# A change to a kernel

A Trainium2 kernel in raw Bass. Each change is traced through the code before it is run; then its result is given, and at the end why.

## The inputs

From the reference program:

~~~python
kernel_name = 'mk_decoder_preln_d4_seqx_r8_38d19d'
~~~

The reference program's inputs, by name, type and shape:

~~~text
x: float32 [32, 64, 256]
ctx_2048: float32 [32, 64, 256]
mask_Bx1xSxS_fk0: float32 [32, 1, 64, 64]
L0_attn_Wq: float32 [256, 256]
L0_attn_bq: float32 [256]
L0_attn_Wk: float32 [256, 256]
L0_attn_bk: float32 [256]
L0_attn_Wv: float32 [256, 256]
L0_attn_bv: float32 [256]
L0_attn_Wo: float32 [256, 256]
L0_attn_bo: float32 [256]
L0_xattn_w: float32 [256]
L0_xattn_u: float32 [256]
L0_ffn_w_gate: float32 [1024, 256]
L0_ffn_w_up: float32 [1024, 256]
L0_ffn_w_down: float32 [256, 1024]
L1_attn_wq: float32 [256, 256]
L1_attn_wk: float32 [256, 64]
L1_attn_wv: float32 [256, 64]
L1_attn_wo: float32 [256, 256]
L1_xattn_Wq: float32 [256, 256]
L1_xattn_Wg: float32 [256, 256]
L1_xattn_bg: float32 [256]
L1_xattn_Wkv: float32 [512, 256]
L1_xattn_Wo: float32 [256, 256]
L1_ffn_w1: float32 [704, 256]
L1_ffn_w2: float32 [704, 256]
L1_ffn_w3: float32 [256, 704]
L2_attn_Win: float32 [1024, 256]
L2_attn_Wconv: float32 [512, 1, 4]
L2_attn_bconv: float32 [512]
L2_attn_Wx: float32 [160, 512]
L2_attn_Wdt: float32 [512, 128]
L2_attn_bdt: float32 [512]
L2_attn_Wout: float32 [256, 512]
L2_attn_A_log: float32 [512, 16]
L2_attn_D: float32 [512]
L2_xattn_Wq: float32 [256, 256]
L2_xattn_Wk: float32 [256, 256]
L2_xattn_Wv: float32 [256, 256]
L2_xattn_Wo: float32 [256, 256]
L2_xattn_gate: float32 [1, 32, 1, 1]
L2_ffn_gate_W_packed: int32 [2048, 128]
L2_ffn_gate_scales: float32 [2048, 8]
L2_ffn_up_W_packed: int32 [2048, 128]
L2_ffn_up_scales: float32 [2048, 8]
L2_ffn_down_W_packed: int32 [256, 1024]
L2_ffn_down_scales: float32 [256, 64]
L3_attn_Wqkv: float32 [8192, 256]
L3_attn_Wz: float32 [4096, 256]
L3_attn_Wb: float32 [32, 256]
L3_attn_Wa: float32 [32, 256]
L3_attn_conv_w: float32 [8192, 4]
L3_attn_dt_bias: float32 [32]
L3_attn_A_log: float32 [32]
L3_attn_norm_w: float32 [128]
L3_attn_Wout: float32 [256, 4096]
L3_xattn_decay: float32 []
L3_xattn_W_in: float32 [256, 256]
L3_xattn_b_in: float32 [256]
L3_xattn_W_out: float32 [256, 256]
L3_xattn_b_out: float32 [256]
L3_xattn_gamma: float32 [256]
L3_xattn_beta: float32 [256]
L3_ffn_gate_w: float32 [256, 32]
L3_ffn_wg: float32 [32, 256, 96]
L3_ffn_wu: float32 [32, 256, 96]
L3_ffn_wd: float32 [32, 96, 256]
L3_ffn_sg: float32 [256, 192]
L3_ffn_su: float32 [256, 192]
L3_ffn_sd: float32 [192, 256]
~~~

## The kernel

This version passes the check below. Parts that the changes do not touch are left out, as marked.

~~~python
from contextlib import ExitStack
import numpy as np
import concourse.bass as bass
from concourse import mybir
F32 = mybir.dt.float32
BF16 = mybir.dt.bfloat16
I32 = mybir.dt.int32
ALU = mybir.AluOpType
ACT = mybir.ActivationFunctionType
AX = mybir.AxisListType
P = 128
B, S, D = 32, 64, 256
TOK = B * S
NT = TOK // P
BPT = P // S
DC = D // P
CH = 512
NCH = TOK // CH
TPC = CH // P
# ... lines 20 to 30 left out
class Scope:
    def __init__(self, nc, g, ctx, tag):
        self.nc, self.g, self.ctx, self.tag = nc, g, ctx, tag
    def sb(self, name, shape, dt=F32):
        return self.ctx.enter_context(self.nc.sbuf_tensor(f"{self.tag}_{name}", shape, dt))
    def ps(self, name, shape, dt=F32):
        return self.ctx.enter_context(self.nc.psum_tensor(f"{self.tag}_{name}", shape, dt))
    def sem(self, *names):
        s = [self.ctx.enter_context(self.nc.semaphore(f"{self.tag}_{n}")) for n in names]
        self.ctx.callback(self.retire, s)
        return s[0] if len(s) == 1 else s
# ... lines 42 to 64 left out
def layer_norm(nc, g, tag, step=1, turned=True, early=None):
# ... lines 66 to 68 left out
    with ExitStack() as ctx:
# ... lines 70 to 79 left out
        with nc.Block() as block:
# ... lines 81 to 173 left out
            def _(pe):
                for i in range(NCH if turned else 0):
                    pe.wait_ge(xd_ready, n0 + i + 1)
                    pe.wait_ge(xa_ready, n0 + i + 1)
                    for c in range(DC):
                        for j in range(TPC):
                            src = g.XN[:, i * TPC + j, c * P:(c + 1) * P] if step == 1 else g.XN[:, i * TPC + j, c::2]
                            mm = pe.transpose(pt[:, i, c, j * P:(j + 1) * P], src, g.ident[:, :])
                        mm.then_inc(t0_ready if c == 0 else t1_ready, 1)
def attention(nc, g, tag, norm, w, hd, scale, rope=False, bias=False, mask_dram=None, gate=None):
    H = D // hd
    R = 32 // hd
    PP = R // 2
    SW = DC * R * S
# ... lines 188 to 192 left out
    with ExitStack() as ctx:
# ... lines 194 to 247 left out
        def take(eng, sem, n=1):
# ... lines 249 to 251 left out
        def schedule(first, tile):
            first()
            for t in range(NT):
                tile(t, t % 2, min(3, NT - 1 - t), t > 0)
        with nc.Block() as block:
            @block.gpsimd
            def _(pool):
# ... lines 259 to 266 left out
                def keys(k, p):
                    take(pool, akeys_ready if p else keys_ready)
                    src = akT[:, :, :] if p else qkT[k][:, 2:4, :]
                    dst = ke[p][k % len(ke[p])]
# ... lines 271 to 430 left out
            def _(act):
# ... lines 432 to 448 left out
                def values(p):
                    take(act, v_ready)
                    act.sem_inc(xs_free, 1)
                    for u in range(2):
                        half = slice(u * S, (u + 1) * S)
                        for pp in range(PP):
                            j = (2 * pp + u) * hd
                            dst = ve[p][half, pp, :, :].rearrange("p b (m d) -> p (b m) d", d=32)[:, :, j:j + hd]
                            src = pm[half, 0:D].rearrange("p (m q d) -> p m q d", q=PP, d=hd)[:, :, pp, :]
# ... lines 458 to 506 left out
            def _(dve):
# ... lines 508 to 518 left out
                def turned(par, k):
                    if not rope:
                        return
                    take(dve, qk_ready)
                    t, bank = (t1, t2)[k], (pm[:, :], ptr[:, 0, :])[k]
                    if bias:
                        for c in range(4):
                            dve.scalar_tensor_tensor(rows(t[:, c, :]), rows(bank[:, c * P:(c + 1) * P]),
                                                     bcol[:, 4 * k + c:4 * k + c + 1], bcm(cs[:, k, :], BPT), ALU.add, ALU.mult)
                    else:
                        dve.tensor_tensor(rows(flat(t[:, :, :])), rows(bank), bcm(cs[:, k, :], 4 * BPT), ALU.mult)
                    dve.drain().then_inc(rot_free if k else pm_free, 1)
                    if k:
                        dve.tensor_tensor(qkT[par][:, :, :], t1[:, :, :], t2[:, :, :], ALU.add)
                        dve.drain().then_inc(keys_ready, 1)
                        dve.sem_inc(qT_ready, 1)
                def softmax(i, par, p, between=None):
                    take(dve, sc_ready)
                    src, dst = heads(psc[:, :, 0:SW]), heads(sc[par][:, :, :])
                    nh = DC * R
                    if p == 0:
# ... lines 540 to 546 left out
                        src = dst
# ... lines 548 to 625 left out
def l0_xattn(nc, g, a):
    with ExitStack() as ctx:
# ... lines 628 to 651 left out
        with nc.Block() as block:
# ... lines 653 to 711 left out
            def _(act):
# ... lines 713 to 725 left out
                def reciprocals(c):
# ... lines 727 to 729 left out
                    act.activation(om[c][:, :], om[c][:, :], ACT.Exp, scale=-1.0).then_inc(rcp_ready, 1)
# ... lines 731 to 758 left out
def bit_ffn(nc, g, tag, norm, wg_d, wu_d, wd_d, hidden, add_eps):
    HP = -(-hidden // (2 * P)) * 2 * P
    HC, HW = HP // P, HP // 2
    with ExitStack() as ctx:
        s = Scope(nc, g, ctx, tag)
        wf = [s.sb(f"wf{k}", [P, DC * HP]) for k in range(3)]
        w_loaded = [s.sem(f"w{k}_loaded") for k in range(3)]
# ... lines 766 to 768 left out
        layer_norm(nc, g, norm, turned=False, early=early)
# ... lines 770 to 791 left out
        ph = s.ps("ph", [P, HP], BF16)
        px = s.ps("px", [P, D], BF16)
        py = s.ps("py", [P, D])
        pw = s.ps("pw", [P, 4])
        (asum_ready, total_ready, winv_ready, wq_ready, wd_scaled, ix_ready, xr_ready, xq_ready, px_ready, xqT_ready, gate_ready,
         up_ready, e_ready, h_ready, ih_ready, hs_ready, hq_ready, ph_ready, hqT_ready, y_ready, y_added) = s.sem(
# ... lines 798 to 809 left out
        with nc.Block() as block:
            @block.vector
            def _(dve):
# ... lines 813 to 819 left out
                def product(t):
                    dve.wait_ge(e_ready, t + 1)
                    dve.wait_ge(up_ready, t + 1)
                    hv = h[t % 2][:, :].rearrange("p (a b) -> p a b", a=2)
                    ev = e[t % 2][:, :].rearrange("p (a b) -> p a b", a=2)
                    dve.scalar_tensor_tensor(hv, pu[:, :, 0:HW], gs[:, 1, t:t + 1], ev, ALU.mult, ALU.mult).then_inc(h_ready, 1)
# ... lines 826 to 836 left out
                def add(t):
                    dve.wait_ge(y_ready, t + 1)
                    x = tile_of(g.X, t)
                    dve.scalar_tensor_tensor(x, py[:, :], ys[:, t:t + 1], x, ALU.mult, ALU.add).then_inc(y_added, 1)
# ... lines 841 to 876 left out
            def _(act):
                act.preload_act_table_set("silu_and_others")
                def scaled_x(t):
                    act.activation(xr[:, t, :], g.XN[:, t, :], ACT.Copy, scale=ix[:, t:t + 1]).then_inc(xr_ready, 1)
                def turned_x(t):
# ... lines 882 to 884 left out
                    act.activation(xqT[t % 2][:, :], px[:, :], ACT.Copy).then_inc(xqT_ready, 1)
                def silu(t):
# ... lines 887 to 889 left out
                    act.activation(e[t % 2][:, :].rearrange("p (a b) -> p a b", a=2), pg[:, :, 0:HW], ACT.Silu,
                                   scale=gs[:, 0, t:t + 1]).then_inc(e_ready, 1)
                def scaled_h(t):
                    act.wait_ge(ih_ready, t + 1)
                    act.activation(h[t % 2][:, :], h[t % 2][:, :], ACT.Copy, scale=ih[:, t:t + 1]).then_inc(hs_ready, 1)
                def turned_h(t):
# ... lines 896 to 898 left out
                    act.activation(hqT[t % 2][:, :], ph[:, :], ACT.Copy).then_inc(hqT_ready, 1)
# ... lines 900 to 904 left out
                act.activation(wf[2][:, :], wf[2][:, :], ACT.Copy, scale=winv[:, 2:3]).then_inc(wd_scaled, 1)
# ... lines 906 to 986 left out
def l1_xattn(nc, g, a):
    EPS = 1e-6
    with ExitStack() as ctx:
# ... lines 990 to 994 left out
        w_loaded = s.sem("w_loaded")
        loads = [(wq, "lin_wq"), (wg, "lin_wg"), (wkv, "lin_wkv"), (bg, "lin_bg"), (same, "lin_same"), (wo, "lin_wo")]
        nl = 16 * len(loads)
        def early(sp):
            for dst, n in loads:
                sp.dma_start(dst[tuple(slice(None) for _ in dst.shape)], a[n]).then_inc(w_loaded, 16)
# ... lines 1001 to 1014 left out
        py = s.ps("py", [P, 2, D])
        (bg_ready, ones_ready, job_ready, fe_ready, f_ready, v_ready, eg_ready, ks_ready, kvm_ready, a_ready,
         den_ready, rc_ready, o_ready, y_ready, y_added) = s.sem(
            "bg_ready", "ones_ready", "job_ready", "fe_ready", "f_ready", "v_ready", "eg_ready", "ks_ready",
            "kvm_ready", "a_ready", "den_ready", "rc_ready", "o_ready", "y_ready", "y_added")
        pr_free = [s.sem(f"pr{k}_free") for k in range(3)]
# ... lines 1021 to 1024 left out
        with nc.Block() as block:
# ... lines 1026 to 1031 left out
            def _(pe):
                pe.wait_ge(w_loaded, nl)
                def job(n, kind, c):
# ... lines 1035 to 1059 left out
                def attend(n, c):
                    if c == 0:
                        pe.wait_ge(kvm_ready, TPC * (n + 1))
                    if 2 * n + c:
                        pe.wait_ge(o_ready, 2 * n + c)
# ... lines 1065 to 1070 left out
                def project(n, h):
                    if h == 0:
                        pe.wait_ge(o_ready, 2 * n + 2)
# ... lines 1074 to 1080 left out
                for n in range(NCH + 1):
# ... lines 1082 to 1098 left out
                    if new:
                        job(n, "K", 2)
# ... lines 1101 to 1103 left out
                    if new:
                        job(n, "K", 3)
# ... lines 1106 to 1108 left out
            def _(act):
                act.wait_ge(bg_ready, 1)
                act.wait_ge(ones_ready, 1)
                def job(n, kind, c):
                    i = turn[n, (kind, c)]
                    bank = pr[i % 3]
                    act.wait_ge(job_ready, i + 1)
                    if kind == "G":
                        act.activation(eg[n % 2][:, c, :], bank[:, :], ACT.Exp, bias=bg[:, c:c + 1], scale=-1.0).then_inc(eg_ready, 1)
                        act.drain().then_inc(pr_free[i % 3], 1)
                        return
                    f = feature(n, (kind, c))
                    w = CH if kind == "Q" else D
# ... lines 1122 to 1125 left out
                    if kind == "K":
# ... lines 1127 to 1129 left out
                        act.activation(vb[t % 3][:, :, 0:P], bank[:, D:2 * D].rearrange("p (c d) -> p c d", c=DC), ACT.Copy).then_inc(v_ready, 1)
                    act.drain().then_inc(pr_free[i % 3], 1)
                def inverse(n, c):
# ... lines 1133 to 1136 left out
                    act.activation(rc[c][:, :], rc[c][:, :], ACT.Exp, scale=-1.0).then_inc(rc_ready, 1)
                for n in range(NCH + 1):
                    new, old = n < NCH, n >= 1
                    if new:
                        job(n, "Q", 0)
                        job(n, "Q", 1)
                        job(n, "G", 0)
                    if old:
                        inverse(n - 1, 0)
                    if new:
                        job(n, "G", 1)
                        job(n, "K", 0)
                    if old:
                        inverse(n - 1, 1)
                    if new:
                        job(n, "K", 1)
                        job(n, "K", 2)
                        job(n, "K", 3)
            @block.vector
            def _(dve):
                dve.wait_ge(w_loaded, nl)
                dve.tensor_scalar(bg[:, :], bg[:, :], -1.0, None, ALU.mult).then_inc(bg_ready, 1)
                def features(n, kind, c):
                    f = feature(n, (kind, c))
                    w = CH if kind == "Q" else D
                    dst = qT[n % 2][:, c, :] if kind == "Q" else kk[(n * TPC + c) % 3][:, :]
                    dve.wait_ge(fe_ready, f + 1)
                    dve.scalar_tensor_tensor(dst, fe[f % 3][:, 0:w], 1.0, fr[f % 3][:, 0:w], ALU.min, ALU.add).then_inc(f_ready, 1)
# ... lines 1165 to 1177 left out
                def divide(n, c):
                    dve.wait_ge(rc_ready, 2 * n + c + 1)
                    dve.tensor_tensor(oT[n % 2][:, c, :], pn[:, :], rc[c][:, :], ALU.mult).then_inc(o_ready, 1)
                def add(n, h):
                    dve.wait_ge(y_ready, 2 * n + h + 1)
                    t = n * TPC + 2 * h
                    dve.tensor_tensor(g.X[:, t:t + 2, :], g.X[:, t:t + 2, :], py[:, :, :], ALU.add).then_inc(y_added, 1)
# ... lines 1185 to 1210 left out
                        add(n - 1, 1)
                    if new:
                        features(n, "K", 3)
                        mask(n, 2)
                        mask(n, 3)
def l2_attn(nc, g, a):
# ... lines 1217 to 1223 stand in the diff
        win = s.sb("win", [P, DC, 2 * DI])
        wx = s.sb("wx", [P, IC, R + 2 * N])
        wdt = s.sb("wdt", [P, DI])
        wout = s.sb("wout", [P, IC, D])
        al = s.sb("al", [P, N, IC])
        vec = s.sb("vec", [P, K + 4, IC])
        w_loaded = s.sem("w_loaded")
        loads = [(win, "ssm_win"), (wx, "ssm_wx"), (wdt, "ssm_wdt"), (wout, "ssm_wout"), (al, "ssm_al"), (vec, "ssm_vec")]
        nl = 16 * len(loads)
        def early(sp):
            for dst, n in loads:
                sp.dma_start(dst[tuple(slice(None) for _ in dst.shape)], a[n]).then_inc(w_loaded, 16)
        layer_norm(nc, g, "2a", early=early)
        hs = [s.sb(f"hs{k}", [P, IC, CH]) for k in range(2)]
        zs = [s.sb(f"zs{k}", [P, IC, CH]) for k in range(2)]
        dtu = [s.sb(f"dtu{k}", [P, IC, CH]) for k in range(2)]
        xn = g.XN[:, :, :].rearrange("p a b -> p (a b)").rearrange("p (k c t) -> p k c t", k=2, c=IC)
        dt = [xn[:, k, :, :] for k in range(2)]
        acc = s.sb("acc", [P, IC, CH])
# ... lines 1243 to 1254 stand in the diff
        py = s.ps("py", [P, 2, CH])
        da = s.ps("da", [P, 2, CH])
        ph = s.ps("ph", [P, 2, CH])
# ... lines 1258 to 1274 stand in the diff
        def jobs_at(q, j):
            if j[0] == "Y":
                return None if q else (0, ("Z", j[1]))
            if j[0] == "O":
                return (q - 1, j) if q else (0, later[j])
            if j[0] == "S" or q + 1 < NQ:
                return q + 1, j
        order = [(0, j) for j in ahead if j[0] != "S"]
        for q in range(NQ):
            for j in sorted(AT, key=AT.get):
# ... lines 1285 to 1287 left out
        turn = {key: i for i, key in enumerate(order)}
        def bank(q, j):
            i = turn[q, j]
            return pp[:, i % 2, :], pp_free[i % 2], i // 2
        def split(u):
# ... lines 1293 to 1307 stand in the diff
            for u in range(NU):
                q, at = u // (IC * N), u % (IC * N)
                for j in sorted(AT, key=AT.get):
                    if jobs_at(q, j) and AT[j] + after.get(jobs_at(q, j)[1][0], 0) == at:
# ... lines 1312 to 1318 stand in the diff
                skip(2 * (2 * NQ - 1) + cc)
            for j in (("O", 0), ("O", 1)):
                job(NQ - 1, j)
        with nc.Block() as block:
            @block.sync
            def _(sp):
                def store(q):
                    sp.wait_ge(bc_ready, q + 1)
                    for w in range(2):
                        sp.dma_start(bct[q % 2][:, w, :], bcs[w * N:(w + 1) * N, :]).then_inc(bc_stored, 16)
                store(0)
                for i in range(NU // 2):
                    q, n = i // (2 * N), i % N
                    if i % (2 * N) == 20 and q + 1 < NQ:
                        store(q + 1)
                    if i % (2 * N) == 0:
# ... lines 1335 to 1342 stand in the diff
            @block.tensor
            def _(pe):
                pe.wait_ge(w_loaded, nl)
                def job(q, j):
                    kind, c = j
                    if kind == "S":
                        return
                    out, free, uses = bank(q, j)
                    xt = g.XT[:, :, q * CH:(q + 1) * CH]
                    if uses:
                        pe.wait_ge(free, uses)
                    if kind in "HZ":
                        oc = c if kind == "H" else IC + c
                        for kc in range(DC):
                            mm = pe.matmul(out, win[:, kc, oc * P:(oc + 1) * P], xt[:, kc, :], start=kc == 0, stop=kc == DC - 1)
                        mm.then_inc(raw_ready if kind == "H" else z_ready, 1)
                    elif kind == "X":
                        cs = slice(0, R) if c == 0 else slice(R, R + 2 * N)
                        for kc in range(IC):
# ... lines 1362 to 1367 stand in the diff
                    else:
                        if c == 0:
                            pe.wait_ge(yz_ready, IC * (q + 1))
                        for k in range(2):
                            t = (2 * c + k) * P
# ... lines 1373 to 1390 stand in the diff
                act.wait_ge(w_loaded, nl)
                act.activation(al[:, :, :], al[:, :, :], ACT.Exp).then_inc(a_exp, 1)
                def decay(u):
                    k, n, cc = split(u)
                    q, c = k // 2, k % 2 * 2 + cc
                    act.activation(nb(factor(u))[:, :, 1:S], nb(dt[q % 2][:, c, :])[:, :, 1:S], ACT.Exp,
                                   scale=al[:, n, c:c + 1]).then_inc(da_ready, 1)
                def job(q, j):
                    kind, c = j
                    if kind == "H":
                        out, free, uses = bank(q, j)
                        act.wait_ge(raw_ready, q * IC + c + 1)
                        act.activation(acc[:, c, :], out, ACT.Copy, scale=tap(K - 1, c)).then_inc(tap_ready, 1)
                    elif kind == "S":
                        if q:
                            for n in range(NDX):
                                decay((q - 1) * IC * N + silu_at + n)
                        act.preload_act_table_set("silu_and_others")
                        if q:
                            act.activation(zs[(q - 1) % 2][:, :, :], zs[(q - 1) % 2][:, :, :], ACT.Silu).then_inc(zs_ready, 1)
                        if q < NQ:
                            if q >= 2:
                                act.wait_ge(skip_done, IC * (q - 1))
# ... lines 1414 to 1417 left out
                    elif kind == "X":
                        out, free, uses = bank(q, j)
                        act.wait_ge(x_ready, 2 * q + c + 1)
                        if c == 0:
                            act.activation(dtin[:, :], out, ACT.Copy).then_inc(dtin_ready, 1)
# ... lines 1423 to 1429 stand in the diff
                        act.wait_ge(m_ready, q * IC + c + 1)
                        act.activation(sa[:, c % 2, :], out, ACT.Abs, bias=tap(K + 2, c))
                        act.drain().then_inc(free, 1)
                        act.activation(sa[:, c % 2, :], sa[:, c % 2, :], ACT.Exp, scale=-1.0)
                        act.drain()
                        act.activation(sa[:, c % 2, :], sa[:, c % 2, :], ACT.Ln, bias=g.ones[:, 0:1]).then_inc(sp_ready, 1)
                    elif kind == "Z":
                        out, free, uses = bank(q, j)
                        act.wait_ge(z_ready, q * IC + c + 1)
                        if q >= 2:
                            act.wait_ge(yz_ready, IC * (q - 1))
# ... lines 1441 to 1447 stand in the diff
                        act.wait_ge(a_exp, 2)
                    if n == 0:
                        act.wait_ge(dt_ready, q * IC + c + 1)
                    if apart(u):
                        return
# ... lines 1453 to 1459 stand in the diff
                    kind, c = j
                    if kind == "D" and q * IC + c >= 2:
                        pool.wait_ge(sp_ready, q * IC + c + 1)
                        pool.tensor_tensor(dt[q % 2][:, c, :], mm0[:, c % 2, :], sa[:, c % 2, :], ALU.add).then_inc(dt_ready, 1)
                        pool.drain()
                        pool.tensor_tensor(dtu[q % 2][:, c, :], dt[q % 2][:, c, :], hs[q % 2][:, c, :], ALU.mult)
                        pool.drain()
                def gated(t):
                    q, c = t // IC, t % IC
                    pool.wait_ge(zs_ready, q + 1)
                    pool.wait_ge(skip_done, t + 1)
                    pool.tensor_tensor(yy[:, c, :], yy[:, c, :], zs[q % 2][:, c, :], ALU.mult).then_inc(yz_ready, 1)
                def product(u):
                    if u < 0 or not pooled(u):
                        return
                    m = pool_count[u] - 1
                    pool.wait_ge(scan_done, u + 1)
                    if m >= 2:
                        pool.wait_ge(add_done, by_pool[m - 2] + 1)
                    pool.tensor_tensor(hp[m % 2][:, :], hb[m % 2][:, :], bcn[u // 2 % NB][:, 1, :], ALU.mult).then_inc(hp_ready, 1)
                def unit(u):
                    k, n, cc = split(u)
                    q, c, i = k // 2, k % 2 * 2 + cc, u // 2
                    if u < 2:
# ... lines 1484 to 1496 stand in the diff
                dve.wait_ge(w_loaded, nl)
                dve.wait_ge(a_exp, 1)
                dve.tensor_scalar(flat(al[:, :, :]), flat(al[:, :, :]), -1.0, None, ALU.mult)
                for k in range(2):
                    dve.memset(nb(da[:, k, :])[:, :, 0:1], 0.0)
                for k in range(NDX):
                    dve.memset(nb(dx[:, k, :])[:, :, 0:1], 0.0)
                dve.drain().then_inc(a_exp, 1)
                def job(q, j):
                    kind, c = j
                    if kind == "H":
                        out, free, uses = bank(q, j)
                        dve.wait_ge(tap_ready, q * IC + c + 1)
                        dst, src = nb(acc[:, c, :]), nb(out)
                        for k in range(1, K):
                            dve.scalar_tensor_tensor(dst[:, :, k:S], src[:, :, 0:S - k], tap(K - 1 - k, c), dst[:, :, k:S], ALU.mult, ALU.add)
                            last = dve.drain()
                        last.then_inc(conv_ready, 1)
                        dve.sem_inc(free, 1)
                    elif kind == "D":
                        out, free, uses = bank(q, j)
                        dve.wait_ge(d_ready, q * IC + c + 1)
                        if q * IC + c >= 2:
                            dve.wait_ge(dt_ready, q * IC + c - 1)
                        dve.tensor_scalar(mm0[:, c % 2, :], out, tap(K + 2, c), 0.0, ALU.add, ALU.max).then_inc(m_ready, 1)
                        if q * IC + c < 2:
                            dve.wait_ge(sp_ready, c + 1)
                            dve.drain()
                            dve.tensor_tensor(dt[q][:, c, :], mm0[:, c, :], sa[:, c, :], ALU.add).then_inc(dt_ready, 1)
                            dve.drain()
                            dve.tensor_tensor(dtu[q][:, c, :], dt[q][:, c, :], hs[q][:, c, :], ALU.mult).then_inc(dtu_ready, 1)
                    elif kind == "O":
                        out, free, uses = bank(q, j)
                        dve.wait_ge(o_ready, 2 * q + c + 1)
                        x0 = q * TPC + 2 * c
                        xv = g.X[:, x0:x0 + 2, :]
                        dve.tensor_tensor(xv, xv, out.rearrange("p (k d) -> p k d", d=D), ALU.add).then_inc(free, 1)
                def skip(t):
# ... lines 1535 to 1558 stand in the diff
    NBLK = H // BW
    W1 = 2 * NW * BW
    with ExitStack() as ctx:
        s = Scope(nc, g, ctx, "nv")
        w = s.sb("w", [P, NBLK, 2, NW, BW])
        pk = [s.sb(f"pk{k}", [P, NW, BW], I32) for k in range(2)]
        scl = [s.sb(f"scl{k}", [P, NW, BW]) for k in range(2)]
        pk0_loaded, pk1_loaded = s.sem("pk0_loaded", "pk1_loaded")
# ... lines 1567 to 1585 left out
        py = s.ps("py", [P, 2, DC, CH])
        (code_ready, cst_ready, part_ready, sign_ready, scaled, w_ready, g_ready, u_ready, sq_ready, z_ready, th_ready,
         done, sum_done, yt_ready, tt_ready) = s.sem(
            "code_ready", "cst_ready", "part_ready", "sign_ready", "scaled", "w_ready", "g_ready", "u_ready", "sq_ready",
# ... lines 1590 to 1595 left out
        before = [sum(u < k for u in units) for k in range(len(items) + 1)]
        turns = [k - before[k] for k in range(len(items) + 1)]
        flat3 = lambda t: t.rearrange("p a b c -> p (a b c)")
        with nc.Block() as block:
            @block.sync
            def _(sp):
                for b in range(2, NBLK):
                    sp.wait_ge(scaled, b - 1)
                    codes_in(sp, b)
            @block.tensor
            def _(pe):
                def gate_up(k, b, t0, n):
                    for c, dst, ready in ((0, pg, g_ready), (1, pu, u_ready)):
                        for kc in range(DC):
                            mm = pe.matmul(dst[:, k % 2, :], w[:, b, kc, c, n:BW:2], g.XT[:, kc, t0:t0 + CH], start=kc == 0, stop=kc == DC - 1)
                        mm.then_inc(ready, 1)
                def down(k):
# ... lines 1613 to 1615 left out
                    src = it[before[k] % NIT]
                    for oc in range(DC):
                        mm = pe.matmul(py[:, i, oc, :], w[:, b, n, 2, oc * P:(oc + 1) * P], src[:, :], start=b == 0 and n == 0,
                                       stop=b == NBLK - 1 and n == 1)
                    mm.then_inc(sum_done, 1)
                def turn(k):
                    _, h, i = items[k]
                    pe.wait_ge(yt_ready, 2 * h + i + 1)
                    for half, bank in ((0, pg), (1, pu)):
                        for j in range(2):
                            for oc in range(DC):
                                t0 = (2 * half + j) * P
                                mm = pe.transpose(bank[:, k % 2, j * D + oc * P:j * D + (oc + 1) * P], yT[i][:, oc, t0:t0 + P], g.ident[:, :])
# ... lines 1629 to 1642 left out
            def _(act):
                act.preload_act_table_set("exp_and_others")
                def parts(b):
# ... lines 1646 to 1650 left out
                    act.activation(t1[:, :], flat3(mi[:, :, :, :]), ACT.Identity, bias=cst[:, 0:1], scale=2.0).then_inc(part_ready, 1)
                    act.activation(flat3(sgn[:, :, :, :]), flat3(si[:, :, :, :]), ACT.Identity, bias=cst[:, 1:2], scale=-2.0).then_inc(sign_ready, 1)
                parts(0)
                for k, x in enumerate(items):
                    if x[0] == "U":
# ... lines 1656 to 1659 left out
                        act.activation(sq[k % 2][:, :], sq[k % 2][:, :], ACT.Tanh, scale=0.7978845608028654).then_inc(th_ready, 1)
# ... lines 1661 to 1663 left out
                    else:
                        _, h, i = x
                        act.wait_ge(sum_done, before[k] - 2 * (1 - i))
                        act.activation(yT[i][:, :, :], py[:, i, :, :], ACT.Copy).then_inc(yt_ready, 1)
                act.preload_act_table_set("natural_log_exp_and_others")
            @block.vector
            def _(dve):
# ... lines 1671 to 1673 left out
                def codes(b):
# ... lines 1675 to 1677 left out
                    src = pk[b % 2][:, :, :]
# ... lines 1679 to 1687 left out
                def scales(b):
                    dve.wait_ge(sign_ready, b + 1)
                    both = sgn[:, :, :, :].rearrange("p a b c -> p a (b c)")
                    dve.tensor_tensor(both, both, bcm(scl[b % 2][:, :, :].rearrange("p b c -> p (b c)"), 2), ALU.mult).then_inc(scaled, 1)
# ... lines 1692 to 1736 left out
def l3_attn(nc, g, a):
    NKH, K, H = 16, 4, 32
    NS = TPC * 2
# ... lines 1740 to 1743 left out
    OZ, OT = WC, WC + DC * 2 * P
    WALL = OT + 4 * K
    with ExitStack() as ctx:
# ... lines 1747 to 1753 left out
        c_loaded = s.sem("c_loaded")
        loads = [(wab, "dn_wab"), (rw, "dn_rows"), (nw, "dn_norm"), (msk, "dn_masks"), (small, "dn_small"), (lt, "dn_later")]
        nl = 16 * len(loads)
        def early(sp):
            for dst, n in loads:
                sp.dma_start(dst[tuple(slice(None) for _ in dst.shape)], a[n]).then_inc(c_loaded, 16)
# ... lines 1760 to 1797 left out
        cc = s.sb("cc", [P, NS])
# ... lines 1799 to 1809 left out
        ) = s.sem(
# ... lines 1811 to 1829 left out
        def take(eng, sem, n=1):
            count = taken.setdefault(id(eng), {})
            count[sem] = count.get(sem, 0) + n
            eng.wait_ge(sem, count[sem])
        def schedule(step):
            for i in range(NSTEP + 4):
                step(i)
        with nc.Block() as block:
            @block.sync
            def _(sp):
# ... lines 1840 to 1861 left out
                for b in range(BPT):
                    for j in range(TPC):
                        sp.dma_start(cum[b, :, :, j, :], csT[j * H:(j + 1) * H, :, b * S:(b + 1) * S]).then_inc(cum_stored, 16)
# ... lines 1865 to 1883 left out
            def _(pe):
# ... lines 1885 to 1962 left out
                def step(i):
# ... lines 1964 to 2042 left out
                    if new:
                        take(pe, sqr_ready)
                        pe.transpose(bC[:, P:2 * P], sqr[:, :], g.ident[:, :]).then_inc(sst_ready, 1)
# ... lines 2046 to 2076 left out
            def _(act):
# ... lines 2078 to 2087 left out
                def tap(i, gi, bank):
                    take(act, p_ready)
                    act.activation(acc[:, gi, :], bank[:, :], ACT.Copy,
                                   scale=w[i // NCH % 2][:, OT + gi * K + K - 1:OT + gi * K + K]).then_inc(tap_ready, 1)
# ... lines 2092 to 2094 left out
                def silu_turned(gi):
                    take(act, conv_ready)
                    src = acc[:, gi, :].rearrange("p (j b t) -> p j b t", b=BPT, t=S)
                    dst = cv[:, gi, :].rearrange("p (j b t) -> p j b t", b=BPT, t=S)
# ... lines 2099 to 2208 left out
            def _(pool):
                pool.wait_ge(c_loaded, nl)
                take(pool, cum_done, 1)
                def decays(i):
# ... lines 2213 to 2215 left out
                    for h in range(2):
                        own = cs[:, q * TPC:(q + 1) * TPC, kh * 2 + h:kh * 2 + h + 1].broadcast_to([P, TPC, S])
# ... lines 2218 to 2255 left out
            def _(dve):
# ... lines 2257 to 2269 left out
                def conv(i, gi, bank):
                    take(dve, tap_ready)
                    dst, src = slots(acc[:, gi, :]), slots(bank[:, :])
# ... lines 2273 to 2367 left out
def l3_xattn(nc, g, a):
    with ExitStack() as ctx:
# ... lines 2370 to 2393 left out
        py = s.ps("py", [P, 2, TPC, D])
# ... lines 2395 to 2532 left out
def l3_ffn(nc, g, a):
# ... lines 2534 to 2537 left out
    with ExitStack() as ctx:
# ... lines 2539 to 2560 left out
        rows_ = nc.dram_tensor("moe_rows", [E, TOK], F32, kind="Internal").ap()
        pg = s.ps("pg", [P, 2, CH])
        pu = s.ps("pu", [P, 2, CH])
        py = s.ps("py", [P, TPC, CH])
# ... lines 2565 to 2581 left out
        with nc.Block() as block:
            @block.sync
            def _(sp):
# ... lines 2585 to 2591 left out
                for j, (n, k) in enumerate(loads):
# ... lines 2593 to 2596 left out
                    for lo, hi, e in parts(k):
                        src = a["moe_one"] if e is None else rows_[e:e + 1, n * CH:(n + 1) * CH]
# ... lines 2599 to 2728 left out
        g.X = s.sb("X", [P, NT, D])
# ... lines 2730 to 2734 left out
        g.ident = s.sb("ident", [P, P])
# ... lines 2736 to 2780 left out
def more_layout(a, i):
    a["wkv_wu"] = np.stack([cols(i["L0_xattn_w"]), cols(i["L0_xattn_u"])], 1)
    a["l0f_wg"], a["l0f_wu"], a["l0f_wd"] = kp(i["L0_ffn_w_gate"].T), kp(i["L0_ffn_w_up"].T), kp(i["L0_ffn_w_down"].T)
    hp = 768
# ... lines 2785 to 2868 left out
~~~

## The check

Each version is built for the chip and then run in the instruction-level simulator with its race detector on. The run must end, and the outputs must be finite and agree with the reference within bounds. A version can fail by a data race, a semaphore race, a deadlock, NaN or inf, wrong values, a read of memory that it has not written, or a refusal by the build. The simulator fills memory that was never written with NaN and refuses most reads of bytes that still belong to an earlier tile.

## Change 1, to the kernel above

~~~diff
--- before.py
+++ after.py
@@ -1217,7 +1217,7 @@
     DI, N, K, R = 512, 16, 4, 128
     IC = DI // P
     NQ = TOK // CH
-    NB, NUB, NHC, NDX = 4, 4, 4, 4
+    NB, NUB, NHU, NHT, NDX = 4, 4, 2, 2, 4
     NU = NQ * IC * N
     with ExitStack() as ctx:
         s = Scope(nc, g, ctx, "ssm")
@@ -1243,12 +1243,14 @@
         sa = s.sb("sa", [P, 2, CH])
         mm0 = s.sb("mm0", [P, 2, CH])
         dtin = s.sb("dtin", [P, CH])
-        bcs = s.sb("bcs", [2 * N, CH])
+        bcs = s.sb("bcs", [P, CH])
+        ct = [s.sb(f"ct{k}", [P, TPC, N]) for k in range(2)]
         bcn = [s.sb(f"bcn{k}", [P, 2, CH]) for k in range(NB)]
         ub = [s.sb(f"ub{k}", [P, CH]) for k in range(NUB)]
         dx = s.sb("dx", [P, NDX, CH])
         hb = [s.sb(f"hb{k}", [P, CH]) for k in range(2)]
-        hc = [s.sb(f"hc{k}", [P, CH]) for k in range(NHC)]
+        hu = [s.sb(f"hu{k}", [P, CH]) for k in range(NHU)]
+        ht = [s.sb(f"ht{k}", [P, CH]) for k in range(NHT)]
         hp = [s.sb(f"hp{k}", [P, CH]) for k in range(2)]
         yy = s.sb("yy", [P, IC, CH])
         bct = [nc.dram_tensor(f"ssm_bct{k}", [N, 2, CH], F32, kind="Internal").ap() for k in range(2)]
@@ -1258,17 +1260,17 @@
         pp = s.ps("pp", [P, 2, CH])
         (a_exp, pp0_free, pp1_free, raw_ready, tap_ready, conv_ready, hs_ready, z_ready, x_ready, dtin_ready,
          bc_ready, bc_stored, d_ready, sp_ready, m_ready, dt_ready, dtu_ready, da_ready, ub_ready, scan_done,
-         hc_ready, hp_ready, add_done, skip_done, zs_ready, yz_ready, o_ready) = s.sem(
+         turned_done, ht_ready, hp_ready, ubd_ready, c_ready, bcs_zeroed, add_done, skip_done, zs_ready, yz_ready, o_ready) = s.sem(
             "a_exp", "pp0_free", "pp1_free", "raw_ready", "tap_ready", "conv_ready", "hs_ready", "z_ready",
             "x_ready", "dtin_ready", "bc_ready", "bc_stored", "d_ready", "sp_ready", "m_ready", "dt_ready", "dtu_ready", "da_ready",
-            "ub_ready", "scan_done", "hc_ready", "hp_ready", "add_done", "skip_done", "zs_ready", "yz_ready", "o_ready")
+            "ub_ready", "scan_done", "turned_done", "ht_ready", "hp_ready", "ubd_ready", "c_ready", "bcs_zeroed", "add_done", "skip_done", "zs_ready", "yz_ready", "o_ready")
         pp_free = [pp0_free, pp1_free]
         bcn_loaded = [s.sem(f"bcn{k}_loaded") for k in range(NB)]
         tap = lambda k, c: vec[:, k, c:c + 1]
         nb = lambda t: t.rearrange("p (b t) -> p b t", t=S)
-        ahead = [("H", 0), ("H", 1), ("H", 2), ("H", 3), ("S", 0), ("X", 0), ("D", 0), ("X", 1), ("D", 1)]
+        ahead = [("H", 0), ("H", 1), ("H", 2), ("H", 3), ("S", 0), ("X", 0), ("D", 0), ("X", 1), ("D", 1), ("C", 0)]
         AT = {("H", 0): 2, ("H", 1): 5, ("H", 2): 8, ("H", 3): 11, ("O", 0): 14, ("O", 1): 17, ("S", 0): 20, ("X", 0): 23,
-              ("X", 1): 25, ("D", 0): 31, ("D", 1): 34, ("D", 2): 37, ("D", 3): 40, ("Z", 0): 43, ("Z", 1): 46, ("Z", 2): 49,
+              ("X", 1): 25, ("C", 0): 28, ("D", 0): 31, ("D", 1): 34, ("D", 2): 37, ("D", 3): 40, ("Z", 0): 43, ("Z", 1): 46, ("Z", 2): 49,
               ("Z", 3): 52}
         AT.update({("Y", c): 3 + 3 * c for c in range(IC)})
         later = {("O", 0): ("D", 2), ("O", 1): ("D", 3)}
@@ -1293,15 +1295,18 @@
             k, n, cc = u // (2 * N), u // 2 % N, u % 2
             return k, n, cc
         def pooled(u):
-            k, n, cc = split(u)
-            return cc == 1 and (n % 4 != 0 if k % 2 == 0 else n % 2 == 0)
+            r = u % (2 * N)
+            return r < 2 or r % 3 == 1
+        def own(u):
+            return u % 8 == 6
         silu_at = AT["S", 0]
         apart = lambda u: 0 <= u % (IC * N) - silu_at < NDX
         factor = lambda u: dx[:, u % (IC * N) - silu_at, :] if apart(u) else da[:, u % 2, :]
         by_pool = [u for u in range(NU) if pooled(u)]
-        by_dve = [u for u in range(NU) if not pooled(u)]
+        by_turn = [u for u in range(NU) if not pooled(u)]
         pool_count = [sum(x <= u for x in by_pool) for u in range(NU)]
-        dve_count = [sum(x <= u for x in by_dve) for u in range(NU)]
+        turn_count = [sum(x <= u for x in by_turn) for u in range(NU)]
+        own_count = [sum(own(x) for x in range(u + 1)) for u in range(NU)]
         def schedule(job, unit, skip, after):
             for j in ahead:
                 job(0, j)
@@ -1312,7 +1317,7 @@
                         job(*jobs_at(q, j))
                 k = u // (2 * N)
                 for cc in range(2):
-                    if k and u % (2 * N) == 3 + cc + after.get("skip", 0):
+                    if k and u % (2 * N) == 4 + cc + after.get("skip", 0):
                         skip(2 * (k - 1) + cc)
                 unit(u)
             for cc in range(2):
@@ -1335,8 +1340,9 @@
                         sp.wait_ge(bc_stored, 32 * (q + 1))
                     if i >= NB:
                         last = 2 * (i - NB) + 1
-                        sp.wait_ge(ub_ready, last + 1)
-                        sp.wait_ge(hc_ready, dve_count[last])
+                        sp.wait_ge(ub_ready, last + 1 - own_count[last])
+                        if own_count[last]:
+                            sp.wait_ge(ubd_ready, own_count[last])
                         if pool_count[last]:
                             sp.wait_ge(hp_ready, pool_count[last])
                     sp.dma_start(bcn[i % NB][:, :, :], bct[q % 2][n:n + 1, :, :].broadcast_to([P, 2, CH])).then_inc(bcn_loaded[i % NB], 16)
@@ -1362,6 +1368,13 @@
                             pe.wait_ge(hs_ready, IC * q + kc + 1)
                             mm = pe.matmul(out[0:cs.stop - cs.start, :], wx[:, kc, cs], hs[q % 2][:, kc, :], start=kc == 0, stop=kc == IC - 1)
                         mm.then_inc(x_ready, 1)
+                    elif kind == "C":
+                        pe.wait_ge(bc_ready, q + 1)
+                        if q == 0:
+                            pe.wait_ge(bcs_zeroed, 1)
+                        for j in range(TPC):
+                            mm = pe.transpose(out[:, j * P:(j + 1) * P], bcs[:, j * P:(j + 1) * P], g.ident[:, :])
+                        mm.then_inc(c_ready, 1)
                     elif kind == "D":
                         pe.wait_ge(dtin_ready, q + 1)
                         pe.matmul(out, wdt[:, c * P:(c + 1) * P], dtin[:, :], start=True, stop=True).then_inc(d_ready, 1)
@@ -1373,18 +1386,38 @@
                             for kc in range(IC):
                                 mm = pe.matmul(out[:, k * D:(k + 1) * D], yy[:, kc, t:t + P], wout[:, kc, :], start=kc == 0, stop=kc == IC - 1)
                         mm.then_inc(o_ready, 1)
-                def unit(u):
+                def turned(u):
+                    m = turn_count[u] - 1
+                    pe.wait_ge(scan_done, u + 1)
+                    if m >= 2:
+                        pe.wait_ge(ht_ready, m - 1)
+                    for j in range(TPC):
+                        mm = pe.transpose(ph[:, m % 2, j * P:(j + 1) * P], hu[m % NHU][:, j * P:(j + 1) * P], g.ident[:, :])
+                    mm.then_inc(turned_done, 1)
+                def summed(u):
                     k, n, cc = split(u)
-                    if pooled(u):
-                        pe.wait_ge(hp_ready, pool_count[u])
-                        src = hp[(pool_count[u] - 1) % 2]
-                    else:
-                        pe.wait_ge(hc_ready, dve_count[u])
-                        src = hc[(dve_count[u] - 1) % NHC]
                     turn_ = 2 * k + cc
                     if n == 0 and turn_ >= 2:
                         pe.wait_ge(skip_done, turn_ - 1)
-                    pe.matmul(py[:, turn_ % 2, :], g.ident[:, :], src[:, :], start=n == 0, stop=n == N - 1).then_inc(add_done, 1)
+                    if pooled(u):
+                        pe.wait_ge(hp_ready, pool_count[u])
+                        pe.matmul(py[:, cc, :], g.ident[:, :], hp[(pool_count[u] - 1) % 2][:, :], start=n == 0,
+                                  stop=n == N - 1).then_inc(add_done, 1)
+                        return
+                    m = turn_count[u] - 1
+                    pe.wait_ge(ht_ready, m + 1)
+                    for j in range(TPC):
+                        mm = pe.matmul(py[:, cc, j * P:(j + 1) * P], ht[m % NHT][:, j * P:(j + 1) * P], g.ident[:, :],
+                                       start=False, stop=n == N - 1 and j == TPC - 1)
+                    mm.then_inc(add_done, 1)
+                def unit(u):
+                    if not pooled(u):
+                        turned(u)
+                    if u >= 2:
+                        summed(u - 2)
+                    if u == NU - 1:
+                        summed(u - 1)
+                        summed(u)
                 schedule(job, unit, lambda t: None, {})
             @block.scalar
             def _(act):
@@ -1423,7 +1456,14 @@
                         else:
                             if q:
                                 act.wait_ge(bc_stored, 32 * q)
-                            act.activation(bcs[:, :], out[0:2 * N, :], ACT.Copy).then_inc(bc_ready, 1)
+                            else:
+                                act.wait_ge(bcs_zeroed, 1)
+                            act.activation(bcs[0:2 * N, :], out[0:2 * N, :], ACT.Copy).then_inc(bc_ready, 1)
+                        act.drain().then_inc(free, 1)
+                    elif kind == "C":
+                        out, free, uses = bank(q, j)
+                        act.wait_ge(c_ready, q + 1)
+                        act.activation(ct[q % 2][:, :, :], out.rearrange("p (j r) -> p j r", j=TPC)[:, :, N:2 * N], ACT.Copy)
                         act.drain().then_inc(free, 1)
                     elif kind == "D":
                         out, free, uses = bank(q, j)
@@ -1441,7 +1481,25 @@
                         act.activation(zs[q % 2][:, c, :], out, ACT.Copy).then_inc(free, 1)
                         if c == IC - 1:
                             act.drain()
+                def scaled(u):
+                    if u < 0 or pooled(u):
+                        return
+                    k, n, cc = split(u)
+                    m = turn_count[u] - 1
+                    act.wait_ge(turned_done, m + 1)
+                    if m >= NHT:
+                        act.wait_ge(add_done, by_turn[m - NHT] + 1)
+                    for j in range(TPC):
+                        last = act.activation(ht[m % NHT][:, j * P:(j + 1) * P], ph[:, m % 2, j * P:(j + 1) * P], ACT.Copy,
+                                              scale=ct[k // 2 % 2][:, j, n:n + 1])
+                    last.then_inc(ht_ready, 1)
                 def unit(u):
+                    ahead_of(u)
+                    scaled(u - 2)
+                    if u == NU - 1:
+                        scaled(u - 1)
+                        scaled(u)
+                def ahead_of(u):
                     k, n, cc = split(u)
                     q, c = k // 2, k % 2 * 2 + cc
                     if u == 0:
@@ -1453,7 +1511,7 @@
                     if u >= 2:
                         act.wait_ge(scan_done, u - 1 - (NDX if apart(u - 2) else 0))
                     decay(u)
-                schedule(job, unit, lambda t: None, {"H": 5, "X": 4, "D": 6, "Z": 5})
+                schedule(job, unit, lambda t: None, {"H": 5, "X": 4, "C": 4, "D": 6, "Z": 5})
             @block.gpsimd
             def _(pool):
                 def job(q, j):
@@ -1484,13 +1542,15 @@
                         pool.wait_ge(dtu_ready, u + 1)
                     if cc == 0:
                         pool.wait_ge(bcn_loaded[i % NB], 16 * (i // NB + 1))
-                    if u >= NUB:
-                        pool.wait_ge(scan_done, u - NUB + 1)
-                    pool.tensor_tensor(ub[u % NUB][:, :], dtu[q % 2][:, c, :], bcn[i % NB][:, 0, :], ALU.mult).then_inc(ub_ready, 1)
+                    if not own(u):
+                        if u >= NUB:
+                            pool.wait_ge(scan_done, u - NUB + 1)
+                        pool.tensor_tensor(ub[u % NUB][:, :], dtu[q % 2][:, c, :], bcn[i % NB][:, 0, :], ALU.mult).then_inc(ub_ready, 1)
                     product(u - 2)
                     if u == NU - 1:
                         product(u - 1)
                         product(u)
+                pool.memset(bcs[:, :], 0.0).then_inc(bcs_zeroed, 1)
                 schedule(job, unit, gated, {"D": 8, "skip": 3})
             @block.vector
             def _(dve):
@@ -1535,24 +1595,33 @@
                     q, c = t // IC, t % IC
                     dve.wait_ge(add_done, (t // 2 * N + N - 1) * 2 + t % 2 + 1)
                     dve.scalar_tensor_tensor(yy[:, c, :], hs[q % 2][:, c, :], tap(K + 3, c), py[:, t % 2, :], ALU.mult, ALU.add).then_inc(skip_done, 1)
+                def product(u):
+                    k, n, cc = split(u)
+                    q, c, i = k // 2, k % 2 * 2 + cc, u // 2
+                    dve.wait_ge(bcn_loaded[i % NB], 16 * (i // NB + 1))
+                    dve.wait_ge(dt_ready, q * IC + c + 1)
+                    if u >= NUB:
+                        dve.wait_ge(scan_done, u - NUB + 1)
+                    dve.tensor_tensor(ub[u % NUB][:, :], dtu[q % 2][:, c, :], bcn[i % NB][:, 0, :], ALU.mult).then_inc(ubd_ready, 1)
                 def unit(u):
-                    i = u // 2
+                    if u + 1 < NU and own(u + 1):
+                        product(u + 1)
                     dve.wait_ge(da_ready, u + 1)
-                    dve.wait_ge(ub_ready, u + 1)
+                    if own(u):
+                        dve.wait_ge(ubd_ready, own_count[u])
+                    else:
+                        dve.wait_ge(ub_ready, u + 1 - own_count[u])
                     if pooled(u):
                         m = pool_count[u] - 1
                         if m >= 2:
                             dve.wait_ge(hp_ready, m - 1)
-                        dve.tensor_tensor_scan(hb[m % 2][:, :], factor(u), ub[u % NUB][:, :], 0.0, ALU.mult, ALU.add).then_inc(scan_done, 1)
+                        dst = hb[m % 2]
                     else:
-                        m = dve_count[u] - 1
-                        if m >= 2:
-                            dve.wait_ge(hc_ready, m - 1)
-                        dve.tensor_tensor_scan(ph[:, m % 2, :], factor(u), ub[u % NUB][:, :], 0.0, ALU.mult, ALU.add).then_inc(scan_done, 1)
-                        if m >= NHC:
-                            dve.wait_ge(add_done, by_dve[m - NHC] + 1)
-                        dve.wait_ge(scan_done, u + 1)
-                        dve.tensor_tensor(hc[m % NHC][:, :], ph[:, m % 2, :], bcn[i % NB][:, 1, :], ALU.mult).then_inc(hc_ready, 1)
+                        m = turn_count[u] - 1
+                        if m >= NHU:
+                            dve.wait_ge(turned_done, m - NHU + 1)
+                        dst = hu[m % NHU]
+                    dve.tensor_tensor_scan(dst[:, :], factor(u), ub[u % NUB][:, :], 0.0, ALU.mult, ALU.add).then_inc(scan_done, 1)
                 schedule(job, unit, skip, {"H": 5, "D": 4, "O": 4})
 def l2_ffn(nc, g, a):
     H, BW, NW, NIT = 2048, 256, 3, 3
~~~

### Trace

1. The diff, hunk by hunk.
- Constants: `NHC` becomes `NHU, NHT = 2, 2`.
- SBUF: `bcs` grows to `[P, CH]`; new `ct[0..1]` `[P, 4, 16]`, `hu[0..1]`, `ht[0..1]`; `hc` goes.
- Semaphores: `hc_ready` goes; `turned_done, ht_ready, ubd_ready, c_ready, bcs_zeroed` come. Job `("C", 0)` at slot 28, last in `ahead`.
- `pooled` redefined, new `own`, `by_turn`, `turn_count`, `own_count`.
- `skip` slot moves from 3 to 4.
- SP: the `bcn` reload waits on `ub_ready`, `ubd_ready`, `hp_ready`.
- PE: job C transposes `bcs` into `pp`; `turned` writes `ph`; `summed` writes `py`, two units late.
- ACT: `bcs[0:32]` write, job C copies to `ct`, `scaled` writes `ht`.
- Pool: skips `own` units, memsets `bcs`.
- DVE: `product` writes `ub` for own units; the scan goes to `hb` or `hu`.

2. Numbers: IC=4, N=16, NQ=4, NU=256, 64 units per q. Pooled r: 0,1,4,7,...,31 (12 per 32). Turned: u=2,3,5,6,8,9,... with m=0,1,2,3,4,5. Own: u=6,14,22,...,254. `ph` and `pp` halves are 512 fp32, one bank each; no PSUM is added.

3. `py` accumulation. n=0 means r=0,1, both pooled, so `start=n == 0` covers all 512 columns and 128 partitions of bank cc. The Trainium skill, PSUM — Partial Sum Buffer, states that a matmul without the first flag adds where the bit is set. The `start=False` blocks of u=2,3 therefore add. `turn_ % 2` equals cc. At n=15, r=30 is turned and r=31 pooled; both set stop. One `add_done` per unit in u order, so `skip`'s count 31, 32 for t=0,1 still means u=30, 31.

4. Values. `ph = hu^T` has tokens on partitions. `bcs` rows 16..31 are what `store` writes as `bct[:, 1, :]`; after the transpose they are columns N:2N of block j, so `ct[:, j, n]` is C per token. `matmul(py, ht, ident)` gives `ht.T`, channel by token. The product equals the old `ph * bcn[:, 1, :]`. Transposes are fp32 SBUF to PSUM, the scale is an fp32 `[P,1]` SBUF pointer, and the Pool memset is in SBUF. Rows 32..127 of `bcs` are written by the memset, and both the ACT write and PE read wait on `bcs_zeroed`.

5. `hu`, `ph`, `ht` rings. Scan m=2 overwrites `hu[0]` after `turned_done >= 1`. `turned` m=2 overwrites `ph[:, 0]` after `ht_ready >= 1`, which the last activation of `scaled` m=0 raises. `scaled` m=2 (u=5) overwrites `ht[0]` after `add_done >= by_turn[0] + 1 = 3`, that is `summed(2)`. `summed` reads after `ht_ready >= m + 1`. All three rings close at m=159 by the same arithmetic.

6. Deadlock? PE at unit 5: `turned(5)` needs scan 5 and `scaled(2)` (ACT unit 4); `summed(3)` needs `scaled(3)` (ACT unit 5), which needs `turned(3)` and `scan_done >= 4`, both earlier. DVE `skip(0)` at unit 36 needs `summed(30)` at PE unit 32, which needs `scaled(30)` at ACT unit 32 and scan 30. PE `summed(32)` at unit 34 has turn_=2 and waits `skip_done >= 1` (t=0, DVE unit 36). DVE units 34, 35 come before that: scan 34 is m=20, needs `turned_done >= 19` (u=29 is m=18); scan 35 is m=21, needs 20 (u=30 is m=19), PE unit 30. ACT `ahead_of(35)` follows `scaled(32)`, pooled, a return. `summed(33)` at PE unit 35 waits `skip_done >= 2`, DVE unit 37, needing `summed(31)` and, before it, scan 36 (pooled, decay 36 after `scaled(33)`, a return). No cycle there. Job C: PE slot 28 needs `bc_ready`, ACT slot 25+4=29, which precedes `scaled(27)` and follows `scaled(26)`, needing PE unit 26. Bank order X0, X1, C, D0: C shares X0's bank, freed at ACT slot 27; D0 at PE 31 needs X1's, freed at 29; D1 at PE 34 needs C's, freed at ACT 32. The chain is acyclic. Lines 1285 to 1287 that fill `order` are left out.

7. `ct`. Written by ACT with a `drain` after; read by ACT. `ct[(q+1)%2]` is written at slot 32 of q, and its last readers were `scaled` at units 0,1 of q. Between lies ACT's X1 `drain` at slot 29. `bcs` rewrite for q+1 against PE job C of q: ACT waited `c_ready >= q + 1` earlier, which orders it.

8. `bcn` reload. i=4: last=1, `ub_ready >= 2`, `hp_ready >= 2`. i=7: last=7, own_count=1, `ub_ready >= 7`, `ubd_ready >= 1`, `hp_ready >= 4`. Readers of slot 3 are u=6 (DVE) and u=7 (Pool, both rows); all are counted. The dropped `hc_ready` wait guarded a read that no longer exists. For own u, `ub[u % 4]` is rewritten after `scan_done >= u - 3` and read after `ubd_ready`. `product(6)` at DVE unit 5 needs load i=3, unconditioned.

9. The moved read of `dtu`. DVE `product(u)` reads `dtu[q % 2][:, c, :]` after `dve.wait_ge(dt_ready, q * IC + c + 1)`. Own units are even, so c is 0 or 2. Who writes `dtu`? For index 0 and 1, DVE itself; index 0 is followed by the `drain` in job D1. For index >= 2, Pool: `tensor_tensor(dt...).then_inc(dt_ready, 1)`, `drain`, `tensor_tensor(dtu...)` with no increment, `drain`. So `dt_ready` is raised before the `dtu` write and does not cover it. Does another wait? First case: q=0, c=2, u=38, issued at the top of DVE unit 37. Job D2 of q=0 comes from `later[("O", 0)]`, Pool slot 14+8=22. Pool's unit 22 is own; unit 23 writes `ub` after the drain and raises `ub_ready`. DVE unit 23 waits `ub_ready >= 24 - 3 = 21`, which is that increment (non-own units 0..23 number 21). The drain after the `dtu` write precedes it, and the Trainium skill, PSUM — Partial Sum Buffer, states that a drain waits for the engine to go idle. The suspicion closes through `ub_ready`.

10. Later q. D0 for q+1: Pool slot 39 of q, D2: slot 45; first own reads are u=70 and u=102. Many `ub_ready` waits lie between. Reverse hazard: Pool rewrites `dtu[0][:, 0]` for q=2 at unit 103; last DVE read is u=30. Pool unit 37 waits `scan_done >= 34`, and scan 30 waited `ubd_ready >= 4`. For c=2: last read u=62, rewrite at unit 109, covered alike.

11. `skip` at slots 4,5, Pool `gated` at 7,8 (t from 2(k-1)). PE job O0 at slot 14 needs `yz_ready`, raised after `zs_ready` and `skip_done`. At k even, `gated` needs `zs_ready >= q+1` for its q; k=1 places t=0,1 at u=39, while S runs at slot 20 under `jobs_at` with argument q+1, silu of `zs[q]`. Z jobs of q=0 go through "Y" at slots 3..12, +5 on ACT, so before slot 20; `zs_ready = 1` at u=20 precedes 39. For t=2,3 (u=71) the same count suffices. `hs` rewrite waits `skip_done`, unchanged in value.

12. Semaphores: four more in this scope, each with a single incrementing engine. SBUF grows by two `ct` of 256 bytes per partition; `hc` 4 tiles equals `hu` plus `ht`, and `bcs` keeps 2 KiB per partition.

13. Weighing. No cycle, value error or unwritten read was found. The riskiest new access is DVE's read of Pool-written `dtu`, which `dt_ready` does not order; it is closed by `dve.wait_ge(ub_ready, u + 1 - own_count[u])` at unit 23, behind `pool.drain()`. The forecast is a pass, with a race or a hang in the denser schedule as the remaining risk.

Verdict before the run: it passes the check (chance of passing: 66 in 100).

### Result

The version passed the check. It also gave the right result on a Trainium2 chip.

## Why change 1 passed

A near version failed with a data race:

~~~text
RaceCondition: Single-core race (core 0)
WRITE(ssm_ub2) without proper synchronization with prior op READ(ssm_ub2) which is DVE instruction #1381, but this WRITE is only synchronized with DVE instructions through #1380.
Prior Instruction I-14978 : DVE TensorScalarPtr wait:S[ssm_turned_done]>=10 out=[dt.float32@ssm_hu1_set:[[512, 128], [1, 512]]] in=[dt.float32@ssm_da_set:[[1024, 128], [1, 512]], 0, dt.float32@ssm_ub2_set:[[512, 128], [1, 512]]] op0=AluOpType.mult reverse0=False op1=AluOpType.add reverse1=False apply_transpose=False is_tensor_scalar_addr=False is_scalar_tensor_tensor=True is_tensor_tensor_scan=True negate_second_output=False  update:S[ssm_scan_done]++1
[cut]
~~~

From that version to this one:

~~~diff
--- before.py
+++ after.py
@@ -1409,5 +1409,5 @@
                     for j in range(TPC):
                         mm = pe.matmul(py[:, cc, j * P:(j + 1) * P], ht[m % NHT][:, j * P:(j + 1) * P], g.ident[:, :],
-                                       start=False, stop=n == N - 1)
+                                       start=False, stop=n == N - 1 and j == TPC - 1)
                     mm.then_inc(add_done, 1)
                 def unit(u):
@@ -1601,4 +1601,6 @@
                     dve.wait_ge(bcn_loaded[i % NB], 16 * (i // NB + 1))
                     dve.wait_ge(dt_ready, q * IC + c + 1)
+                    if u >= NUB:
+                        dve.wait_ge(scan_done, u - NUB + 1)
                     dve.tensor_tensor(ub[u % NUB][:, :], dtu[q % 2][:, c, :], bcn[i % NB][:, 0, :], ALU.mult).then_inc(ubd_ready, 1)
                 def unit(u):
~~~

The change gives `ub` a second writer: for `own` units (`u % 8 == 6`) DVE's `product` writes `ub[u % NUB]`, always `ub2`. That slot was last read by the scan of unit u-4, on DVE too. The line `dve.wait_ge(scan_done, u - NUB + 1)` orders the write after that scan's completion. `scan_done` counts one scan per unit, so u-3 is met exactly when scan u-4 has finished. In the kernel before the change Pool made every `ub` write, those of `u >= NUB` behind its own `pool.wait_ge(scan_done, u - NUB + 1)`.

The near version lacks the DVE wait. Its message names a write of `ssm_ub2` not ordered after a scan that reads `ssm_ub2` into `ssm_hu1` under `turned_done>=10`. That wait gives m=11: `hu[1]`, unit 18, slot 2. The printed text omits the writer. The next write of slot 2 after unit 18 is that of unit 22, an `own` unit, so it is DVE's `product(22)`, which now waits `scan_done >= 19`. The other line that differs, the `stop` flag in `summed`, touches `py`, not `ub`.

The rule comes from the message: queue order on DVE does not order a write after an earlier read of the same bytes; a semaphore wait does. The Trainium skill, VectorE: DVE Perf Modes, measures the same-engine hazard for read-after-write only, and no chip run of the near version is shown.

The trace in hindsight. For the reported race, step 8 decided it: "`ub[u % 4]` is rewritten after `scan_done >= u - 3`", the wait that the near version lacks. It got one sentence, while step 13 named the `dtu` read as the riskiest access.

Two details of the trace are wrong, and neither changes the verdict. Step 7 places the last readers of `ct[(q+1)%2]` at units 0 and 1 of q; unit 1 runs `scaled` for r=31, which is pooled and returns, so the last read is at unit 0. Step 11 places t=0,1 at u=39 and t=2,3 at u=71; t=1 comes at u=40 and t=3 at u=72.

Step 6 rested on the left-out lines that fill `order`. The result settles the doubt over a hang or race in the denser schedule for the simulator, and the chip run gave right values.

To carry over. When a write into a ring slot moves to the engine that also reads the slot, check that the wait on the previous reader's completion semaphore moves with it or that an explicit drain stands in for it; on DVE the race check does not accept queue order alone.
